# A change to a kernel

A Trainium2 kernel in Tile. Each change is traced through the code before it is run; then its result is given, and at the end why.

## The inputs

From the reference program:

~~~python
kernel_name = 'mk_xattn_seq_d4_seqx_r4_0c6d8c'
~~~

The reference program's inputs, by name, type and shape:

~~~text
x: float32 [2, 1024, 256]
ctx_1024: float32 [2, 77, 256]
mask_1xS2_bf0: bool [1, 77]
L0_xattn_norm1_scale: float32 [256]
L0_xattn_norm2_scale: float32 [256]
L0_xattn_Wq: float32 [256, 256]
L0_xattn_bq: float32 [256]
L0_xattn_Wk: float32 [256, 256]
L0_xattn_bk: float32 [256]
L0_xattn_Wv: float32 [256, 256]
L0_xattn_bv: float32 [256]
L0_xattn_Wz: float32 [256, 256]
L0_xattn_bz: float32 [256]
L0_xattn_Wgz: float32 [256, 256]
L0_xattn_bgz: float32 [256]
L0_xattn_Wgh: float32 [256, 256]
L0_xattn_bgh: float32 [256]
L0_xattn_Wg1: float32 [256, 64]
L0_xattn_bg1: float32 [64]
L0_xattn_Wg2: float32 [64, 256]
L0_xattn_bg2: float32 [256]
L0_xattn_Wgc1: float32 [256, 64]
L0_xattn_bgc1: float32 [64]
L0_xattn_Wgc2: float32 [64, 256]
L0_xattn_bgc2: float32 [256]
L0_xattn_Awq: float32 [256, 256]
L0_xattn_abq: float32 [256]
L0_xattn_Awk: float32 [256, 256]
L0_xattn_abk: float32 [256]
L0_xattn_Awv: float32 [256, 256]
L0_xattn_abv: float32 [256]
L0_xattn_Awo: float32 [256, 256]
L0_xattn_abo: float32 [256]
L0_xattn_Wf1: float32 [256, 1024]
L0_xattn_bf1: float32 [1024]
L0_xattn_Wf2: float32 [1024, 256]
L0_xattn_bf2: float32 [256]
L1_xattn_norm1_w: float32 [256]
L1_xattn_norm1_b: float32 [256]
L1_xattn_norm2_w: float32 [256]
L1_xattn_norm2_b: float32 [256]
L1_xattn_norm3_w: float32 [256]
L1_xattn_norm3_b: float32 [256]
L1_xattn_gamma1: float32 [256]
L1_xattn_gamma2: float32 [256]
L1_xattn_fc1_w: float32 [4, 256]
L1_xattn_fc1_b: float32 [4]
L1_xattn_fc2_w: float32 [256, 4]
L1_xattn_fc2_b: float32 [256]
L2_xattn_Wq: float32 [256, 256]
L2_xattn_bq: float32 [256]
L2_xattn_Wk: float32 [256, 256]
L2_xattn_bk: float32 [256]
L2_xattn_Wv: float32 [256, 256]
L2_xattn_bv: float32 [256]
L2_xattn_Wo: float32 [256, 256]
L2_xattn_ln_gamma: float32 [256]
L2_xattn_ln_beta: float32 [256]
L3_xattn_m_norm_w: float32 [256]
L3_xattn_in_proj_w: float32 [256, 1288]
L3_xattn_conv_w: float32 [768, 4]
L3_xattn_conv_b: float32 [768]
L3_xattn_dt_bias: float32 [8]
L3_xattn_A_log: float32 [8]
L3_xattn_D_skip: float32 [8]
L3_xattn_gnorm_w: float32 [512]
L3_xattn_out_proj_w: float32 [512, 256]
L3_xattn_ca_ln_w: float32 [256]
L3_xattn_ca_ln_b: float32 [256]
L3_xattn_Wq: float32 [256, 256]
L3_xattn_Wk: float32 [256, 256]
L3_xattn_Wv: float32 [256, 256]
L3_xattn_Wo: float32 [256, 256]
~~~

## The kernel

This version passes the check below. Parts that the changes do not touch are left out, as marked.

~~~python
import math
from contextlib import ExitStack
import concourse.bass as bass
import concourse.tile as tile
from concourse import mybir
from concourse._compat import with_exitstack
from concourse.masks import make_identity
F32 = mybir.dt.float32
U8 = mybir.dt.uint8
AF = mybir.ActivationFunctionType
ALU = mybir.AluOpType
AX = mybir.AxisListType
PSUM = bass.MemoryType.PSUM
P = 128
B = 2
T = 1024
D = 256
M = 77
NB = T // P
NG = B * NB
FF = 1024
DI = 512
NS = 128
HM = 8
GELU_C = math.sqrt(2.0 / math.pi)
VECS = [
# ... lines 27 to 30 left out
ROWS = [
# ... lines 32 to 34 left out
]
def _offsets(items):
    at, n = {}, 0
    for name, size in items:
        at[name] = (n, size)
        n += size
    return at, n
VOFF, NV = _offsets(VECS)
ROFF = [_offsets(r) for r in ROWS]
def bc(ap, axis, n):
    ap = ap.unsqueeze(axis)
    shape = list(ap.shape)
    shape[axis] = n
    return ap.to_broadcast(shape)
@with_exitstack
def tile_xattn_stack(ctx: ExitStack, tc: tile.TileContext, io):
    nc = tc.nc
    const = ctx.enter_context(tc.tile_pool(name="const", bufs=1))
    small = ctx.enter_context(tc.tile_pool(name="small", bufs=4))
    ident = const.tile([P, P], F32, name="ident")
    make_identity(nc, ident)
    onesrow = const.tile([1, B * P], F32, name="onesrow")
    nc.gpsimd.memset(onesrow, 1.0)
    neghalf = const.tile([P, NG], F32, name="neghalf")
    nc.gpsimd.memset(neghalf, -0.5)
    def head_mask(hd, name):
        n = P // hd
        m = const.tile([P, n], F32, name=name)
        nc.gpsimd.memset(m, 1.0)
        nc.gpsimd.affine_select(
            out=m, in_=m, pattern=[[-hd, n]], compare_op=ALU.is_ge, fill=0.0, base=0, channel_multiplier=1
        )
        nc.gpsimd.affine_select(
            out=m, in_=m, pattern=[[hd, n]], compare_op=ALU.is_ge, fill=0.0, base=hd - 1, channel_multiplier=-1
        )
        return m
    hmask = {32: head_mask(32, "hmask32"), 16: head_mask(16, "hmask16")}
    vec = const.tile([P, NV], F32, name="vec")
    nc.sync.dma_start(out=vec, in_=io["vecs"])
    def col(name, i=0):
        return vec[:, VOFF[name][0] + i : VOFF[name][0] + i + 1]
    rows = {}
    def load_rows(pool, i):
        at, n = ROFF[i]
        r = pool.tile([P, n], F32, name=f"rows{i}")
        nc.gpsimd.dma_start(out=r, in_=io[f"rows{i}"].to_broadcast([P, n]))
        for name, (o, size) in at.items():
            rows[name] = r[:, o : o + size]
    def row(name, p=P):
        return rows[name][:p]
    def weight(pool, name, k, n, eng=None):
        w = pool.tile([P, k, n], F32, name="w_" + name)
        (eng or nc.sync).dma_start(out=w, in_=io[name].rearrange("(k p) n -> p k n", p=P))
        return w
    X = const.tile([P, NG, D], F32, name="X")
    ctxT = const.tile([P, 2, B * M], F32, name="ctxT")
    hpre = const.tile([P, NG, 4], F32, name="hpre")
    def rsqrt(src, scale, eps, p, n, tag):
        v = small.tile([p, n], F32, name="rv_" + tag)
        nc.vector.tensor_scalar(v, src, scale, eps, ALU.mult, ALU.add)
        r = small.tile([p, n], F32, name="rr_" + tag)
        nc.gpsimd.tensor_tensor(r, v, neghalf[:p, :n], ALU.pow)
        return r
    def rms(x, n, width, eps, tag, scratch):
        ss = small.tile([P, n], F32, name="ss_" + tag)
        for i in range(n):
            nc.scalar.activation(scratch[:, i], x[:, i], AF.Square, accum_out=ss[:, i : i + 1])
        return rsqrt(ss, 1.0 / width, eps, P, n, tag)
    def layernorm(out, x, n, w, b, p, tag, tmp_pool):
        mv = small.tile([p, n, 2], F32, name="mv_" + tag)
        for i in range(n):
            st = small.tile([p, 6], F32, name="st_" + tag)
            nc.vector.bn_stats(st, x[:, i])
            nc.vector.bn_aggr(mv[:, i], st)
        rstd = rsqrt(mv[:, :, 1], 1.0, 1e-5, p, n, tag)
        nmr = small.tile([p, n], F32, name="nm_" + tag)
        nc.vector.scalar_tensor_tensor(nmr, mv[:, :, 0], -1.0, rstd, ALU.mult, ALU.mult)
        y = tmp_pool.tile([p, n, D], F32, name="lny_" + tag)
        for i in range(n):
            nc.vector.tensor_scalar(
                y[:, i], x[:, i], rstd[:, i : i + 1], nmr[:, i : i + 1], ALU.mult, ALU.add
            )
        nc.gpsimd.tensor_tensor(y, y, bc(w, 1, n), ALU.mult)
        nc.gpsimd.tensor_tensor(out, y, bc(b, 1, n), ALU.add)
    def keys_values(pool, ps, Wk, kb, Wv, vb, hd, tag):
        ng = D // hd // 4
        kT = pool.tile([P, 2, B, M], F32, name="kT_" + tag)
        kp = ps.tile([P, 2, B * M], F32, name="ps")
        for c in range(2):
            for k in range(2):
                nc.tensor.matmul(
                    kp[:, c], Wk[:, k, c * P : (c + 1) * P], ctxT[:, k], start=(k == 0), stop=(k == 1)
                )
        for c in range(2):
            flat = kT[:, c].rearrange("p b m -> p (b m)")
            if kb is None:
                nc.scalar.copy(flat, kp[:, c])
            else:
                nc.scalar.activation(flat, kp[:, c], AF.Identity, bias=col(kb, c))
        kbd = pool.tile([P, ng, B, 4, M], F32, name="kbd_" + tag)
        per_chunk = P // hd
        for g in range(ng):
            c, lo = divmod(4 * g, per_chunk)
            for b in range(B):
                nc.gpsimd.tensor_tensor(
                    kbd[:, g, b], bc(kT[:, c, b], 1, 4), bc(hmask[hd][:, lo : lo + 4], 2, M), ALU.mult
                )
        vp = ps.tile([P, B, D], F32, name="ps")
        for b in range(B):
            for k in range(2):
                nc.tensor.matmul(
                    vp[:M, b], ctxT[:, k, b * M : (b + 1) * M], Wv[:, k], start=(k == 0), stop=(k == 1)
                )
        vh = pool.tile([M, B, D], F32, name="vh_" + tag)
        if vb is None:
            nc.vector.tensor_copy(vh, vp[:M])
        else:
            nc.vector.tensor_tensor(vh, vp[:M], bc(row(vb, M), 1, B), ALU.add)
        return kbd, vh
    def attention(pool, ps, wide, lhsT, kv, b, hd, scale, mask=None):
        kbd, vh = kv
        nh = D // hd
        o_ps = ps.tile([P, nh, hd], F32, name="ps")
        rs = small.tile([P, nh], F32, name="att_rs")
        for gp in range(nh // 8):
            sc = wide.tile([P, 2, 512], F32, name="wide")
            for g in range(2):
                grp = 2 * gp + g
                nc.tensor.matmul(
                    sc[:, g, : 4 * M],
                    lhsT(4 * grp * hd // P),
                    kbd[:, grp, b].rearrange("p h m -> p (h m)"),
                    start=True,
                    stop=True,
                )
            s4 = sc[:, :, : 4 * M].rearrange("p g (h m) -> p g h m", m=M)
            es = pool.tile([P, 2, 4, M], F32, name="att_es")
            if mask is not None:
                keep, drop = mask
                es8 = es.rearrange("p g h m -> p (g h) m")
                for g in range(2):
                    nc.vector.tensor_tensor(es[:, g], s4[:, g], bc(keep, 1, 4), ALU.mult)
                nc.gpsimd.tensor_tensor(es8, es8, bc(drop, 1, 8), ALU.add)
                s4 = es
            mx = small.tile([P, 2, 4], F32, name="att_mx")
            nc.vector.tensor_reduce(mx, s4, AX.X, ALU.max)
            nc.vector.tensor_tensor(es, s4, bc(mx, 3, M), ALU.subtract)
            ef = es.rearrange("p g h m -> p (g h m)")
            nc.scalar.activation(ef, ef, AF.Exp, scale=(scale if mask is None else 1.0))
            sm = small.tile([P, 8], F32, name="att_sm")
            nc.vector.tensor_reduce(sm, es.rearrange("p g h m -> p (g h) m"), AX.X, ALU.add)
            nc.vector.reciprocal(rs[:, 8 * gp : 8 * gp + 8], sm)
            for g in range(2):
                pT = ps.tile([P, 4, P], F32, name="ps")
                for h in range(4):
                    nc.tensor.transpose(pT[:M, h], es[:, g, h], ident)
                pS = pool.tile([M, 4, P], F32, name="att_pS")
                nc.scalar.copy(pS, pT[:M])
                for h in range(4):
                    head = 8 * gp + 4 * g + h
                    nc.tensor.matmul(
                        o_ps[:, head],
                        pS[:, h],
                        vh[:, b, head * hd : (head + 1) * hd],
                        start=True,
                        stop=True,
                    )
        o = pool.tile([P, nh, hd], F32, name="att_o")
        nc.vector.tensor_tensor(o, o_ps, bc(rs, 2, hd), ALU.mult)
        of = o.rearrange("p h e -> p (h e)")
        oT_ps = ps.tile([P, 2, P], F32, name="ps")
        for k in range(2):
            nc.tensor.transpose(oT_ps[:, k], of[:, k * P : (k + 1) * P], ident)
        oT = pool.tile([P, 2, P], F32, name="att_oT")
        nc.scalar.copy(oT, oT_ps)
        return oT
    with ExitStack() as pa:
        w0 = pa.enter_context(tc.tile_pool(name="w0", bufs=1))
        wk2 = pa.enter_context(tc.tile_pool(name="wk2", bufs=2))
        wk1 = pa.enter_context(tc.tile_pool(name="wk1", bufs=1))
        step = pa.enter_context(tc.tile_pool(name="step", bufs=3))
        ps = pa.enter_context(tc.tile_pool(name="ps0", bufs=4, space=PSUM))
        wide = pa.enter_context(tc.tile_pool(name="wide0", bufs=1, space=PSUM))
        psz = pa.enter_context(tc.tile_pool(name="psz", bufs=2, space=PSUM))
        xb0 = wk2.tile([P, B, D], F32, name="xb", bufs=3)
        nc.sync.dma_start(out=xb0, in_=io["x"][:, 0:P, :].rearrange("b t d -> t b d"))
        ctx_t = w0.tile([M, B, D], F32, name="ctx_t")
# ... lines 222 to 224 left out
        Wk = weight(w0, "Wk", 2, D)
        Wg1 = w0.tile([P, 2, P], F32, name="Wg1")
        nc.gpsimd.memset(Wg1, 0.0)
        nc.sync.dma_start(out=Wg1[:, :, 0:64], in_=io["Wg1"].rearrange("(k p) n -> p k n", p=P))
        Wgc1 = w0.tile([P, 2, P], F32, name="Wgc1")
        nc.gpsimd.memset(Wgc1, 0.0)
        nc.sync.dma_start(out=Wgc1[:, :, 64:128], in_=io["Wgc1"].rearrange("(k p) n -> p k n", p=P))
        Wg2 = w0.tile([P, D], F32, name="Wg2")
        nc.gpsimd.memset(Wg2, 0.0)
        nc.sync.dma_start(out=Wg2[0:64], in_=io["Wg2"])
        Wgc2 = w0.tile([P, D], F32, name="Wgc2")
# ... lines 236 to 239 left out
        bgrow = w0.tile([1, 2 * D], F32, name="bgrow")
# ... lines 241 to 243 left out
        Awk = weight(w0, "Awk", 2, D)
        Awv = weight(w0, "Awv", 2, D)
        Awo = weight(w0, "Awo", 2, D)
        Wv = weight(w0, "Wv", 2, D)
        Wf1 = weight(w0, "Wf1", 2, FF)
        Wf2 = weight(w0, "Wf2", 8, D)
        fc1 = w0.tile([P, 2, 4], F32, name="fc1")
        nc.sync.dma_start(out=fc1, in_=io["fc1T"].rearrange("(k p) n -> p k n", p=P))
        hb = w0.tile([P, 6], F32, name="hb")
# ... lines 253 to 257 left out
        xbias = w0.tile([P, D], F32, name="xbias")
        nc.vector.scalar_tensor_tensor(xbias, row("bv"), 0.1, row("abo"), ALU.mult, ALU.add)
        gsum = w0.tile([1, D], F32, name="gsum")
        nc.vector.tensor_tensor(gsum, bgrow[:, 0:D], bgrow[:, D : 2 * D], ALU.add)
        def pre(j, xb):
            xn = wk1.tile([P, B, D], F32, name="xn")
# ... lines 264 to 266 left out
            tp = ps.tile([P, 2, B, P], F32, name="ps")
# ... lines 268 to 270 left out
            xnT = wk2.tile([P, 2, P, B], F32, name="xnT", bufs=3)
# ... lines 272 to 275 left out
            def project(W, src):
                pp = ps.tile([P, 2, P, B], F32, name="ps")
                for c in range(2):
                    for k in range(2):
                        nc.tensor.matmul(
                            pp[:, c], W[:, k, c * P : (c + 1) * P], src[:, k], start=(k == 0), stop=(k == 1)
                        )
                return pp
            zp = project(Wz, xnT)
            z = wk1.tile([P, 2, P, B], F32, name="z")
            hz = wk2.tile([P, P, 2, B], F32, name="hz")
# ... lines 287 to 291 left out
            kt = wk1.tile([P, 2, P, B], F32, name="kt")
            for c in range(2):
                nc.scalar.activation(kt[:, c], kp[:, c], AF.Identity, bias=col("bk", c))
            zg = psz.tile([P, P, 2, B], F32, name="zg")
# ... lines 296 to 306 left out
            gp = ps.tile([P, P * B], F32, name="ps")
# ... lines 308 to 310 left out
            u = wk1.tile([P, P * B], F32, name="gu")
            nc.scalar.activation(u, gp, AF.Identity, bias=col("bg"))
            gl = gelu2(u, P * B, "g")
            g1 = wk2.tile([P, P, 2, B], F32, name="g1")
            th = []
            for i, W in enumerate((Wg2, Wgc2)):
                sp = ps.tile([P, 2, P, B], F32, name="ps")
                tt = wk1.tile([P, P, 2, B], F32, name=f"th{i}")
# ... lines 319 to 331 left out
            q = wk1.tile([P, 2, P, B], F32, name="q")
# ... lines 333 to 335 left out
            qh = wk2.tile([P, 2, P, B], F32, name="qh", bufs=3)
# ... lines 337 to 339 left out
        def gelu2(u, n, tag):
            w = wk2.tile([P, n], F32, name="gw_" + tag)
            nc.scalar.activation(w, u, AF.Square)
            nc.vector.tensor_scalar(w, w, 0.044715, 1.0, ALU.mult, ALU.add)
            nc.gpsimd.tensor_tensor(w, w, u, ALU.mult)
            nc.scalar.activation(w, w, AF.Tanh, scale=GELU_C)
            nc.vector.scalar_tensor_tensor(w, w, 1.0, u, ALU.add, ALU.mult)
            return w
        def scan(h, h_prev, hz, g1, zg):
            for t in range(P):
# ... lines 350 to 355 left out
                d = step.tile([P, 2, B], F32, name="sd")
                r = step.tile([P, 2, B], F32, name="sr")
                th = step.tile([P, 2, B], F32, name="sth")
                m = step.tile([P, 2, B], F32, name="sm")
# ... lines 360 to 366 left out
        cp = ps.tile([P, 2, B, M], F32, name="ps")
# ... lines 368 to 372 left out
        kv0 = keys_values(w0, ps, Awk, "abk", Awv, "abv", 32, "0")
        nxT = w0.tile([P, 2, B, M], F32, name="nxT")
        nf = w0.tile([M, B, 4], F32, name="nf")
        with tc.tile_pool(name="kw", bufs=1) as kw:
            nx = kw.tile([M, B, D], F32, name="nx")
            layernorm(nx, ctx_t, B, row("n1w", M), row("n1b", M), M, "c", kw)
            nxT_ps = ps.tile([P, 2, B, M], F32, name="ps")
            for k in range(2):
# ... lines 381 to 383 left out
            nf_ps = ps.tile([P, B, 4], F32, name="ps")
# ... lines 385 to 388 left out
        def post(j, xb, xnT, h, qh):
            xp = wk1.tile([P, B, D], F32, name="xp")
            nc.gpsimd.tensor_tensor(xp, xb, bc(xbias, 1, B), ALU.add)
            xr = wk2.tile([P, B, D], F32, name="xr")
            for b in range(B):
                oT = attention(
                    wk2, ps, wide, lambda c, b=b: qh[:, c, :, b], kv0, b, 32, 1.0 / math.sqrt(32.0)
                )
                cps = ps.tile([P, D], F32, name="ps")
# ... lines 398 to 407 left out
            xn = wk1.tile([P, B, D], F32, name="xn2")
# ... lines 409 to 411 left out
            tp = ps.tile([P, 2, B, P], F32, name="ps")
# ... lines 413 to 415 left out
            xT = wk1.tile([P, 2, B, P], F32, name="x2T")
            for k in range(2):
                nc.scalar.activation(xT[:, k], tp[:, k], AF.Copy, scale=col("n2", k))
            gT = wk1.tile([P, 4, 2, B, P], F32, name="gT")
            for f2 in range(4):
                fp = ps.tile([P, 2, B * P], F32, name="ps")
# ... lines 422 to 428 left out
                u = wk2.tile([P, 2, B * P], F32, name="fu")
# ... lines 430 to 433 left out
                w = wk2.tile([P, 2 * B * P], F32, name="fw")
# ... lines 435 to 440 left out
            for b in range(B):
                op = ps.tile([P, D], F32, name="ps")
# ... lines 443 to 447 left out
            tq = ps.tile([P, 2, B, P], F32, name="ps")
# ... lines 449 to 451 left out
            nT = wk1.tile([P, 2, B, P], F32, name="nT")
            nc.scalar.copy(nT, tq)
            sc = ps.tile([P, B, M], F32, name="ps")
# ... lines 455 to 457 left out
            mx = small.tile([P, B], F32, name="c_mx")
            nc.vector.tensor_reduce(mx, sc, AX.X, ALU.max)
            es = wk1.tile([P, B, M], F32, name="c_es")
            nc.vector.tensor_tensor(es, sc, bc(mx, 2, M), ALU.subtract)
            nc.scalar.activation(es, es, AF.Exp, scale=1.0 / 16.0)
            sm = small.tile([P, B], F32, name="c_sm")
            nc.vector.tensor_reduce(sm, es, AX.X, ALU.add)
            rs = small.tile([P, B], F32, name="c_rs")
            nc.vector.reciprocal(rs, sm)
            pT = ps.tile([P, B, P], F32, name="ps")
            for b in range(B):
                nc.tensor.transpose(pT[:M, b], es[:, b], ident)
            pS = wk1.tile([M, B, P], F32, name="c_pS")
            nc.scalar.copy(pS, pT[:M])
            hp = ps.tile([P, B, 4], F32, name="ps")
# ... lines 473 to 478 left out
        h_prev = w0.tile([P, 2, B], F32, name="h0")
# ... lines 480 to 482 left out
        for j in range(NB):
            xb, xnT, hz, g1, zg, qh = cur
            h = wk2.tile([P, P, 2, B], F32, name="h")
            with tc.high_priority():
                h_prev = scan(h, h_prev, hz, g1, zg)
            if j + 1 < NB:
                xn_ = wk2.tile([P, B, D], F32, name="xb", bufs=3)
# ... lines 490 to 497 left out
    w3 = ctx.enter_context(tc.tile_pool(name="w3", bufs=1))
# ... lines 499 to 501 left out
    Wq3 = weight(w3, "L3Wq", 2, D, nc.gpsimd)
    Wo3 = weight(w3, "L3Wo", 2, D, nc.gpsimd)
    Wk3 = weight(w3, "L3Wk", 2, D, nc.gpsimd)
    Wv3 = weight(w3, "L3Wv", 2, D, nc.gpsimd)
    for k in range(4):
        nc.gpsimd.tensor_scalar(Wout[:, k], Wout[:, k], col("gn", k), None, ALU.mult)
    with ExitStack() as pb:
        w1 = pb.enter_context(tc.tile_pool(name="w1", bufs=1))
        wk2 = pb.enter_context(tc.tile_pool(name="wkb", bufs=2))
        ps = pb.enter_context(tc.tile_pool(name="psb", bufs=4, space=PSUM))
        wide = pb.enter_context(tc.tile_pool(name="wideb", bufs=2, space=PSUM))
        kv3 = keys_values(w3, ps, Wk3, None, Wv3, None, 32, "3")
        load_rows(w1, 1)
        fc2 = w1.tile([5, D], F32, name="fc2")
        nc.sync.dma_start(out=fc2, in_=io["fc2a"])
        Wq2 = weight(w1, "L2Wq", 2, D)
        Wo2 = weight(w1, "L2Wo", 2, D)
        kv2 = keys_values(
            w1, ps, weight(w1, "L2Wk", 2, D), "k2b", weight(w1, "L2Wv", 2, D), "v2b", 16, "2"
        )
        hg = w1.tile([P, NG, 5], F32, name="hg")
        nc.vector.memset(hg, 1.0)
        nc.scalar.activation(hg[:, :, 0:4], hpre, AF.Gelu)
        hT = w1.tile([5, NG, P], F32, name="hT")
        for q4 in range(NG // 4):
            tp = ps.tile([P, 4, P], F32, name="ps")
            for i in range(4):
                nc.tensor.transpose(tp[:5, i], hg[:, 4 * q4 + i], ident)
            nc.vector.tensor_copy(hT[:, 4 * q4 : 4 * q4 + 4], tp[:5])
        cross = w1.tile([P, NG, D], F32, name="cross")
        ncr = w1.tile([P, NG, D], F32, name="ncr")
        ncT = w1.tile([P, 2, NG, P], F32, name="ncT")
        for g in range(0, NG, 2):
            cp = ps.tile([P, 2, D], F32, name="ps")
            for i in range(2):
                nc.tensor.matmul(cp[:, i], hT[:, g + i], fc2, start=True, stop=True)
            nc.scalar.copy(cross[:, g : g + 2], cp)
            layernorm(ncr[:, g : g + 2], cross[:, g : g + 2], 2, row("n3w"), row("n3b"), P, "n", wk2)
            tp = ps.tile([P, 2, 2, P], F32, name="ps")
# ... lines 541 to 544 left out
        def self_attention(g):
            b = g // NB
            sc = wide.tile([P, 2, 512], F32, name="wide")
            for half in range(2):
                for k in range(2):
                    lo = b * NB + half * 4
                    nc.tensor.matmul(
                        sc[:, half], ncT[:, k, g], ncT[:, k, lo : lo + 4].rearrange("p g t -> p (g t)"),
                        start=(k == 0), stop=(k == 1),
                    )
            scf = sc.rearrange("p a n -> p (a n)")
            mx = small.tile([P, 1], F32, name="s_mx")
            nc.vector.tensor_reduce(mx, scf, AX.X, ALU.max)
            nm = small.tile([P, 1], F32, name="s_nm")
            nc.vector.tensor_scalar(nm, mx, -1.0 / 16.0, None, ALU.mult)
            es = wk2.tile([P, NB, P], F32, name="s_es")
            sm = small.tile([P, 1], F32, name="s_sm")
            nc.scalar.activation(
                es.rearrange("p g t -> p (g t)"), scf, AF.Exp, scale=1.0 / 16.0, bias=nm, accum_out=sm
            )
            rs = small.tile([P, 1], F32, name="s_rs")
            nc.vector.reciprocal(rs, sm)
            pS = wk2.tile([P, NB, P], F32, name="s_pS")
            for half in range(2):
                pT = ps.tile([P, 4, P], F32, name="ps")
                for i in range(4):
                    nc.tensor.transpose(pT[:, i], es[:, 4 * half + i], ident)
                if half == 0:
                    nc.scalar.copy(pS[:, 0:4], pT)
                else:
                    nc.vector.tensor_copy(pS[:, 4:8], pT)
            op = ps.tile([P, D], F32, name="ps")
            for kt in range(NB):
                nc.tensor.matmul(op, pS[:, kt], ncr[:, b * NB + kt], start=(kt == 0), stop=(kt == NB - 1))
            a = wk2.tile([P, D], F32, name="s_a")
            nc.vector.scalar_tensor_tensor(a, op, rs, row("ga1"), ALU.mult, ALU.mult)
            nc.gpsimd.tensor_tensor(a, a, cross[:, g], ALU.add)
            nc.gpsimd.tensor_tensor(a, a, row("ga2"), ALU.mult)
            nc.gpsimd.tensor_tensor(X[:, g], X[:, g], a, ALU.add)
        def channels(src, k_scale, g0, dst):
            for k in range(2):
                tp = ps.tile([P, 4, P], F32, name="ps")
                for i in range(4):
                    nc.tensor.transpose(tp[:, i], src(g0 + i)[:, k * P : (k + 1) * P], ident)
                if k_scale is not None:
                    nc.scalar.activation(dst[:, k], tp, AF.Copy, scale=col(k_scale, k))
                elif k == 0:
                    nc.scalar.copy(dst[:, k], tp)
                else:
                    nc.vector.tensor_copy(dst[:, k], tp)
        def layer2(g0):
            xT = wk2.tile([P, 2, 4, P], F32, name="l2xT")
            channels(lambda g: X[:, g], None, g0, xT)
            qT = wk2.tile([P, 2, 4, P], F32, name="l2qT")
            for c in range(2):
                qp = ps.tile([P, 4 * P], F32, name="ps")
                for k in range(2):
                    nc.tensor.matmul(
                        qp, Wq2[:, k, c * P : (c + 1) * P], xT[:, k].rearrange("p g t -> p (g t)"),
                        start=(k == 0), stop=(k == 1),
                    )
                nc.scalar.activation(
                    qT[:, c].rearrange("p g t -> p (g t)"), qp, AF.Identity, bias=col("q2b", c)
                )
            for i in range(4):
                g = g0 + i
                oT = attention(wk2, ps, wide, lambda c, i=i: qT[:, c, i], kv2, g // NB, 16, 0.25)
                op = ps.tile([P, D], F32, name="ps")
                for k in range(2):
                    nc.tensor.matmul(op, oT[:, k], Wo2[:, k], start=(k == 0), stop=(k == 1))
                xa = wk2.tile([P, 1, D], F32, name="l2x")
                nc.vector.tensor_tensor(xa[:, 0], op, X[:, g], ALU.add)
                layernorm(X[:, g : g + 1], xa, 1, row("ln2g"), row("ln2b"), P, "l2", wk2)
        for g in range(NG):
            self_attention(g)
            if g % 4 == 3:
                layer2(g - 3)
    with ExitStack() as pc:
        big = pc.enter_context(tc.tile_pool(name="big", bufs=1))
        tri = big.tile([P, P], F32, name="tri")
# ... lines 625 to 628 left out
        low = big.tile([P, P], F32, name="low")
# ... lines 630 to 633 left out
        ones = big.tile([P, P], F32, name="ones")
        nc.gpsimd.memset(ones, 1.0)
        mu8 = big.tile([P, M], U8, name="mu8")
        nc.sync.dma_start(out=mu8, in_=io["mask"].to_broadcast([P, M]))
        drop = big.tile([P, M], F32, name="drop")
        keep = big.tile([P, M], F32, name="keep")
        att_scale = 1.0 / math.sqrt(32.0)
# ... lines 641 to 643 left out
        conv = big.tile([P, 6, B, T], F32, name="conv")
        sz = big.tile([P, NG, DI], F32, name="sz")
        dt = big.tile([P, NG, HM], F32, name="dt")
        adt = big.tile([P, NG, HM], F32, name="adt")
        ecum = big.tile([P, NG, HM], F32, name="ecum")
        etot = big.tile([P, NG, HM], F32, name="etot")
        eend = big.tile([P, NG, HM], F32, name="eend")
        flat = lambda t: t.rearrange("p g h -> p (g h)")
        with ExitStack() as pd:
            wkc = pd.enter_context(tc.tile_pool(name="wkc", bufs=2))
            ps = pd.enter_context(tc.tile_pool(name="psc", bufs=7, space=PSUM))
            ps1 = pd.enter_context(tc.tile_pool(name="psd", bufs=1, space=PSUM))
            dtp = ps1.tile([P, NG, HM], F32, name="dtp")
            for b in range(B):
                xT = wkc.tile([P, 2, NB, P], F32, name="mxT", bufs=1)
                for h4 in range(2):
                    g0 = b * NB + 4 * h4
                    xn = wkc.tile([P, 4, D], F32, name="mxn")
# ... lines 662 to 664 left out
                    for k in range(2):
                        tp = ps.tile([P, 4, P], F32, name="ps")
# ... lines 667 to 669 left out
                for ct in range(6):
                    xpad = wkc.tile([P, 3 + T], F32, name="xpad")
                    nc.gpsimd.memset(xpad[:, 0:3], 0.0)
                    for h4 in range(2):
                        cp = ps.tile([P, 4 * P], F32, name="ps")
# ... lines 675 to 690 left out
                for i in range(NB):
                    g = b * NB + i
                    zp = ps.tile([P, DI], F32, name="ps")
# ... lines 694 to 700 left out
            v = wkc.tile([P, NG, HM], F32, name="sp_v", bufs=1)
            nc.vector.tensor_tensor(v, dtp, bc(row("dtb"), 1, NG), ALU.add)
            e = wkc.tile([P, NG, HM], F32, name="sp_e", bufs=1)
            nc.vector.scalar_tensor_tensor(e, v, -1.0, v, ALU.mult, ALU.max)
            nc.scalar.activation(flat(e), flat(e), AF.Exp, scale=-1.0)
            u1 = wkc.tile([P, NG, HM], F32, name="sp_u", bufs=1)
            nc.vector.tensor_scalar(u1, e, 1.0, None, ALU.add)
            lg = wkc.tile([P, NG, HM], F32, name="sp_l", bufs=1)
            nc.scalar.activation(flat(lg), flat(u1), AF.Ln)
            w = wkc.tile([P, NG, HM], F32, name="sp_w", bufs=1)
# ... lines 711 to 716 left out
            nA = small.tile([P, HM], F32, name="nA")
            nc.scalar.activation(nA, row("alog"), AF.Exp)
            nc.vector.scalar_tensor_tensor(adt, dt, -1.0, bc(nA, 1, NG), ALU.mult, ALU.mult)
            for lhsT, dst in ((tri, ecum), (ones, etot), (low, eend)):
                sp = ps.tile([P, NG * HM], F32, name="ps")
                nc.tensor.matmul(sp, lhsT, flat(adt), start=True, stop=True)
                nc.scalar.activation(flat(dst), sp, AF.Exp)
        wk = pc.enter_context(tc.tile_pool(name="wkd", bufs=2))
        ps = pc.enter_context(tc.tile_pool(name="pse", bufs=4, space=PSUM))
        wide = pc.enter_context(tc.tile_pool(name="widee", bufs=2, space=PSUM))
        heads = lambda t: t.rearrange("p (h e) -> p h e", h=HM)
        state = [big.tile([NS, DI], F32, name=f"state{b}") for b in range(B)]
        for b in range(B):
            nc.gpsimd.memset(state[b], 0.0)
        def mamba(b, i):
            g = b * NB + i
            S = state[b]
            tok = slice(i * P, (i + 1) * P)
            BT = conv[:, 4, b, tok]
            CT = conv[:, 5, b, tok]
            xp = ps.tile([P, DI], F32, name="ps")
            for c in range(4):
                nc.tensor.transpose(xp[:, c * P : (c + 1) * P], conv[:, c, b, tok], ident)
            u = wk.tile([P, DI], F32, name="m_u")
            nc.vector.tensor_tensor(heads(u), heads(xp), bc(dt[:, g], 2, 64), ALU.mult)
            y = wk.tile([P, DI], F32, name="m_y")
            nc.vector.tensor_tensor(heads(y), heads(xp), bc(row("dsk"), 2, 64), ALU.mult)
            bp = ps.tile([P, 2, P], F32, name="ps")
            nc.tensor.transpose(bp[:, 0], BT, ident)
            nc.tensor.matmul(bp[:, 1], BT, CT, start=True, stop=True)
            Bt = wk.tile([P, NS], F32, name="m_B")
            nc.scalar.copy(Bt, bp[:, 0])
            GT = wk.tile([P, P], F32, name="m_G")
            nc.vector.tensor_tensor(GT, bp[:, 1], tri, ALU.mult)
            mv = wk.tile([P, HM, P], F32, name="m_mv", bufs=1)
            nc.gpsimd.tensor_tensor(mv, bc(tri, 1, HM), bc(adt[:, g], 2, P), ALU.mult)
            L = wk.tile([P, HM, P], F32, name="m_L")
            lp = wide.tile([P, 2, 512], F32, name="wide")
# ... lines 755 to 762 left out
            ip = ps.tile([P, DI], F32, name="ps")
            nc.tensor.matmul(ip, CT, S, start=True, stop=True)
            t1 = wk.tile([P, DI], F32, name="m_t1")
            nc.vector.tensor_tensor(heads(t1), heads(ip), bc(ecum[:, g], 2, 64), ALU.mult)
            nc.gpsimd.tensor_tensor(y, y, t1, ALU.add)
            yp = ps.tile([P, DI], F32, name="ps")
# ... lines 769 to 773 left out
            uw = wk.tile([P, DI], F32, name="m_uw")
            nc.gpsimd.tensor_tensor(heads(uw), heads(u), bc(eend[:, g], 2, 64), ALU.mult)
            sp = ps.tile([P, DI], F32, name="ps")
# ... lines 777 to 779 left out
            nc.gpsimd.tensor_tensor(y, y, sz[:, g], ALU.mult)
            rstd = rms(y.unsqueeze(1), 1, DI, 1e-5, "y", uw.unsqueeze(1))
            nc.vector.tensor_scalar(y, y, rstd, None, ALU.mult)
            tp = ps.tile([P, 4, P], F32, name="ps")
            for c in range(4):
                nc.tensor.transpose(tp[:, c], y[:, c * P : (c + 1) * P], ident)
            yT = wk.tile([P, 4, P], F32, name="m_yT")
            nc.scalar.copy(yT, tp)
            op = ps.tile([P, D], F32, name="ps")
# ... lines 789 to 791 left out
        def cross_attention(b, i):
            g = b * NB + i
            xl = wk.tile([P, 1, D], F32, name="c_xl")
            layernorm(xl, X[:, g : g + 1], 1, row("lng"), row("lnb"), P, "x3", wk)
            tp = ps.tile([P, 2, P], F32, name="ps")
            for k in range(2):
                nc.tensor.transpose(tp[:, k], xl[:, 0, k * P : (k + 1) * P], ident)
            xT = wk.tile([P, 2, P], F32, name="c_xT")
            nc.scalar.copy(xT, tp)
            qp = ps.tile([P, 2, P], F32, name="ps")
            for c in range(2):
                for k in range(2):
                    nc.tensor.matmul(
                        qp[:, c], Wq3[:, k, c * P : (c + 1) * P], xT[:, k], start=(k == 0), stop=(k == 1)
                    )
            qT = wk.tile([P, 2, P], F32, name="c_qT")
            nc.scalar.copy(qT, qp)
            oT = attention(wk, ps, wide, lambda c: qT[:, c], kv3, b, 32, att_scale, (keep, drop))
            op = ps.tile([P, D], F32, name="ps")
            for k in range(2):
                nc.tensor.matmul(op, oT[:, k], Wo3[:, k], start=(k == 0), stop=(k == 1))
            xo = wk.tile([P, D], F32, name="c_xo")
            nc.vector.tensor_tensor(xo, op, X[:, g], ALU.add)
            nc.sync.dma_start(out=io["out"][b, i * P : (i + 1) * P, :], in_=xo)
        for i in range(NB):
            for b in range(B):
                mamba(b, i)
                cross_attention(b, i)
def _pack(inp):
    import numpy as np
    a = {k: np.asarray(v) for k, v in inp.items()}
    def cols(v):
        return v.reshape(-1, P).T
    l0, l1, l2, l3 = ("L%d_xattn_" % i for i in range(4))
    vecs = {
        "n1": cols(a[l0 + "norm1_scale"]), "bq": cols(a[l0 + "bq"]), "bk": cols(a[l0 + "bk"]),
        "bz": cols(a[l0 + "bz"]), "bg": cols(np.concatenate([a[l0 + "bg1"], a[l0 + "bgc1"]])),
        "bg2": cols(a[l0 + "bg2"]), "bgc2": cols(a[l0 + "bgc2"]), "abq": cols(a[l0 + "abq"]),
        "abk": cols(a[l0 + "abk"]), "n2": cols(a[l0 + "norm2_scale"]), "bf1": cols(a[l0 + "bf1"]),
        "q2b": cols(a[l2 + "bq"]), "k2b": cols(a[l2 + "bk"]), "mn": cols(a[l3 + "m_norm_w"]),
        "cb": cols(a[l3 + "conv_b"]),
        "cw": a[l3 + "conv_w"].reshape(6, P, 4).transpose(1, 0, 2).reshape(P, 24),
        "gn": cols(a[l3 + "gnorm_w"]),
    }
    rows = {
        "abo": a[l0 + "abo"], "bv": a[l0 + "bv"], "abv": a[l0 + "abv"], "bf2": a[l0 + "bf2"],
        "v2b": a[l2 + "bv"],
        "n1w": a[l1 + "norm1_w"], "n1b": a[l1 + "norm1_b"], "n2w": a[l1 + "norm2_w"],
        "n2b": a[l1 + "norm2_b"], "n3w": a[l1 + "norm3_w"], "n3b": a[l1 + "norm3_b"],
        "ga1": a[l1 + "gamma1"], "ga2": a[l1 + "gamma2"],
        "ln2g": a[l2 + "ln_gamma"], "ln2b": a[l2 + "ln_beta"],
        "lng": a[l3 + "ca_ln_w"], "lnb": a[l3 + "ca_ln_b"],
        "dtb": a[l3 + "dt_bias"], "alog": a[l3 + "A_log"], "dsk": a[l3 + "D_skip"],
        "f1b": a[l1 + "fc1_b"],
    }
    out = {
        "x": a["x"], "ctx": a["ctx_1024"], "mask": a["mask_1xS2_bf0"].view(np.uint8),
        "vecs": np.concatenate([vecs[n] for n, _ in VECS], axis=1),
        **{f"rows{i}": np.concatenate([rows[n] for n, _ in r])[None, :] for i, r in enumerate(ROWS)},
        "bgates": np.concatenate([a[l0 + "bgz"], a[l0 + "bgh"]])[None, :],
        "fc1T": a[l1 + "fc1_w"].T, "fc2a": np.concatenate([a[l1 + "fc2_w"].T, a[l1 + "fc2_b"][None, :]]),
        "in_proj": a[l3 + "in_proj_w"], "out_proj": a[l3 + "out_proj_w"],
    }
    for n in ("Wq", "Wk", "Wv", "Wz", "Wgz", "Wgh", "Wg1", "Wg2", "Wgc1", "Wgc2",
              "Awq", "Awk", "Awv", "Awo", "Wf1", "Wf2"):
        out[n] = a[l0 + n]
    for n in ("Wq", "Wk", "Wv", "Wo"):
        out["L2" + n] = a[l2 + n]
        out["L3" + n] = a[l3 + n]
    return {k: np.ascontiguousarray(v) for k, v in out.items()}
def kernel(**inputs):
# ... lines 863 to 866 left out
    for name, a in _pack(inputs).items():
        arrays[f"in_{name}"] = a
        io[name] = nc.dram_tensor(f"in_{name}", a.shape, mybir.dt.from_np(a.dtype), kind="ExternalInput").ap()
    io["out"] = nc.dram_tensor("out_dram", (B, T, D), F32, kind="ExternalOutput").ap()
# ... lines 871 to 875 left out
~~~

## The check

Each version is built for the chip and then run in the instruction-level simulator with its race detector on. The run must end, and the outputs must be finite and agree with the reference within bounds. A version can fail by a data race, a semaphore race, a deadlock, NaN or inf, wrong values, a read of memory that it has not written, or a refusal by the build. The simulator fills memory that was never written with NaN and refuses most reads of bytes that still belong to an earlier tile. Tile gives a tile its slot at its first write; tiles of one tag take their slots in the order in which the code first writes them, while other ready work may be reordered; a deadlock over slots is found when the kernel is built. The race detector takes semaphore waits and drains, with what follows from them, as order. Queue order serves between TensorE's matmuls and transposes, except in the row-tile case below; on another engine it does not order a compute instruction's write after an earlier compute instruction's read, whatever the distance. It also counts as data races, when nothing orders them, two engines on one PSUM bank and 32-partition quadrant, reads included; two matmuls from different row tiles of one tiling mode into one bank and quadrant; and two Pool instructions in which different Q7 cores both read or both write the same 16 partitions, the cores being counted from each operand's start partition. A wait on an engine's compute instruction covers its earlier compute instructions. Most reads of SBUF or PSUM bytes last written under another tensor's name are refused, padding included.

## Change 1, to the kernel above

~~~diff
--- before.py
+++ after.py
@@ -46,6 +46,21 @@
     shape = list(ap.shape)
     shape[axis] = n
     return ap.to_broadcast(shape)
+def interleave(jobs, width):
+    waiting, active, ended = list(jobs), [], set()
+    while waiting or active:
+        for job in list(waiting):
+            if len(active) >= width:
+                break
+            if all(x in ended for x in job[2]):
+                waiting.remove(job)
+                active.append(job)
+        for job in list(active):
+            try:
+                next(job[1])
+            except StopIteration:
+                active.remove(job)
+                ended.add(job[0])
 @with_exitstack
 def tile_xattn_stack(ctx: ExitStack, tc: tile.TileContext, io):
     nc = tc.nc
@@ -154,8 +169,7 @@
     def attention(pool, ps, wide, lhsT, kv, b, hd, scale, mask=None):
         kbd, vh = kv
         nh = D // hd
-        o_ps = ps.tile([P, nh, hd], F32, name="ps")
-        rs = small.tile([P, nh], F32, name="att_rs")
+        o = pool.tile([P, nh, hd], F32, name="att_o")
         for gp in range(nh // 8):
             sc = wide.tile([P, 2, 512], F32, name="wide")
             for g in range(2):
@@ -179,34 +193,40 @@
             mx = small.tile([P, 2, 4], F32, name="att_mx")
             nc.vector.tensor_reduce(mx, s4, AX.X, ALU.max)
             nc.vector.tensor_tensor(es, s4, bc(mx, 3, M), ALU.subtract)
+            yield
             ef = es.rearrange("p g h m -> p (g h m)")
             nc.scalar.activation(ef, ef, AF.Exp, scale=(scale if mask is None else 1.0))
             sm = small.tile([P, 8], F32, name="att_sm")
             nc.vector.tensor_reduce(sm, es.rearrange("p g h m -> p (g h) m"), AX.X, ALU.add)
-            nc.vector.reciprocal(rs[:, 8 * gp : 8 * gp + 8], sm)
+            rs = small.tile([P, 8], F32, name="att_rs")
+            nc.vector.reciprocal(rs, sm)
+            yield
+            pS = pool.tile([M, 2, 4, P], F32, name="att_pS")
             for g in range(2):
                 pT = ps.tile([P, 4, P], F32, name="ps")
                 for h in range(4):
                     nc.tensor.transpose(pT[:M, h], es[:, g, h], ident)
-                pS = pool.tile([M, 4, P], F32, name="att_pS")
-                nc.scalar.copy(pS, pT[:M])
-                for h in range(4):
-                    head = 8 * gp + 4 * g + h
-                    nc.tensor.matmul(
-                        o_ps[:, head],
-                        pS[:, h],
-                        vh[:, b, head * hd : (head + 1) * hd],
-                        start=True,
-                        stop=True,
-                    )
-        o = pool.tile([P, nh, hd], F32, name="att_o")
-        nc.vector.tensor_tensor(o, o_ps, bc(rs, 2, hd), ALU.mult)
+                nc.scalar.copy(pS[:, g], pT[:M])
+            yield
+            o_ps = ps.tile([P, 8, hd], F32, name="ps")
+            for h in range(8):
+                head = 8 * gp + h
+                nc.tensor.matmul(
+                    o_ps[:, h],
+                    pS[:, h // 4, h % 4],
+                    vh[:, b, head * hd : (head + 1) * hd],
+                    start=True,
+                    stop=True,
+                )
+            nc.vector.tensor_tensor(o[:, 8 * gp : 8 * gp + 8], o_ps, bc(rs, 2, hd), ALU.mult)
+            yield
         of = o.rearrange("p h e -> p (h e)")
         oT_ps = ps.tile([P, 2, P], F32, name="ps")
         for k in range(2):
             nc.tensor.transpose(oT_ps[:, k], of[:, k * P : (k + 1) * P], ident)
         oT = pool.tile([P, 2, P], F32, name="att_oT")
         nc.scalar.copy(oT, oT_ps)
+        yield
         return oT
     with ExitStack() as pa:
         w0 = pa.enter_context(tc.tile_pool(name="w0", bufs=1))
@@ -390,9 +410,9 @@
             xp = wk1.tile([P, B, D], F32, name="xp")
             nc.gpsimd.tensor_tensor(xp, xb, bc(xbias, 1, B), ALU.add)
             xr = wk2.tile([P, B, D], F32, name="xr")
-            for b in range(B):
-                oT = attention(
-                    wk2, ps, wide, lambda c, b=b: qh[:, c, :, b], kv0, b, 32, 1.0 / math.sqrt(32.0)
+            def mix(b):
+                oT = yield from attention(
+                    wk2, ps, wide, lambda c: qh[:, c, :, b], kv0, b, 32, 1.0 / math.sqrt(32.0)
                 )
                 cps = ps.tile([P, D], F32, name="ps")
                 for k in range(2):
@@ -405,6 +425,7 @@
                         start=False, stop=(k == 1), skip_group_check=True,
                     )
                 nc.vector.tensor_tensor(xr[:, b], cps, xp[:, b], ALU.add)
+            interleave([(b, mix(b), ()) for b in range(B)], B)
             xn = wk1.tile([P, B, D], F32, name="xn2")
             rstd = rms(xr, B, D, 1e-6, "r", xn)
             for b in range(B):
@@ -557,6 +578,7 @@
             nc.vector.tensor_reduce(mx, scf, AX.X, ALU.max)
             nm = small.tile([P, 1], F32, name="s_nm")
             nc.vector.tensor_scalar(nm, mx, -1.0 / 16.0, None, ALU.mult)
+            yield
             es = wk2.tile([P, NB, P], F32, name="s_es")
             sm = small.tile([P, 1], F32, name="s_sm")
             nc.scalar.activation(
@@ -564,6 +586,7 @@
             )
             rs = small.tile([P, 1], F32, name="s_rs")
             nc.vector.reciprocal(rs, sm)
+            yield
             pS = wk2.tile([P, NB, P], F32, name="s_pS")
             for half in range(2):
                 pT = ps.tile([P, 4, P], F32, name="ps")
@@ -573,9 +596,11 @@
                     nc.scalar.copy(pS[:, 0:4], pT)
                 else:
                     nc.vector.tensor_copy(pS[:, 4:8], pT)
+                yield
             op = ps.tile([P, D], F32, name="ps")
             for kt in range(NB):
                 nc.tensor.matmul(op, pS[:, kt], ncr[:, b * NB + kt], start=(kt == 0), stop=(kt == NB - 1))
+            yield
             a = wk2.tile([P, D], F32, name="s_a")
             nc.vector.scalar_tensor_tensor(a, op, rs, row("ga1"), ALU.mult, ALU.mult)
             nc.gpsimd.tensor_tensor(a, a, cross[:, g], ALU.add)
@@ -592,9 +617,11 @@
                     nc.scalar.copy(dst[:, k], tp)
                 else:
                     nc.vector.tensor_copy(dst[:, k], tp)
-        def layer2(g0):
+        queries = {}
+        def layer2_queries(g0):
             xT = wk2.tile([P, 2, 4, P], F32, name="l2xT")
             channels(lambda g: X[:, g], None, g0, xT)
+            yield
             qT = wk2.tile([P, 2, 4, P], F32, name="l2qT")
             for c in range(2):
                 qp = ps.tile([P, 4 * P], F32, name="ps")
@@ -606,19 +633,25 @@
                 nc.scalar.activation(
                     qT[:, c].rearrange("p g t -> p (g t)"), qp, AF.Identity, bias=col("q2b", c)
                 )
-            for i in range(4):
-                g = g0 + i
-                oT = attention(wk2, ps, wide, lambda c, i=i: qT[:, c, i], kv2, g // NB, 16, 0.25)
-                op = ps.tile([P, D], F32, name="ps")
-                for k in range(2):
-                    nc.tensor.matmul(op, oT[:, k], Wo2[:, k], start=(k == 0), stop=(k == 1))
-                xa = wk2.tile([P, 1, D], F32, name="l2x")
-                nc.vector.tensor_tensor(xa[:, 0], op, X[:, g], ALU.add)
-                layernorm(X[:, g : g + 1], xa, 1, row("ln2g"), row("ln2b"), P, "l2", wk2)
-        for g in range(NG):
-            self_attention(g)
-            if g % 4 == 3:
-                layer2(g - 3)
+            queries[g0] = qT
+        def layer2(g):
+            i = g % 4
+            qT = queries[g - i]
+            oT = yield from attention(wk2, ps, wide, lambda c: qT[:, c, i], kv2, g // NB, 16, 0.25)
+            op = ps.tile([P, D], F32, name="ps")
+            for k in range(2):
+                nc.tensor.matmul(op, oT[:, k], Wo2[:, k], start=(k == 0), stop=(k == 1))
+            xa = wk2.tile([P, 1, D], F32, name="l2x")
+            nc.vector.tensor_tensor(xa[:, 0], op, X[:, g], ALU.add)
+            yield
+            layernorm(X[:, g : g + 1], xa, 1, row("ln2g"), row("ln2b"), P, "l2", wk2)
+        jobs = []
+        for g0 in range(0, NG, 4):
+            four = range(g0, g0 + 4)
+            jobs += [(("self", g), self_attention(g), ()) for g in four]
+            jobs.append((("q", g0), layer2_queries(g0), [("self", g) for g in four]))
+            jobs += [(("l2", g), layer2(g), [("q", g0)]) for g in four]
+        interleave(jobs, 4)
     with ExitStack() as pc:
         big = pc.enter_context(tc.tile_pool(name="big", bufs=1))
         tri = big.tile([P, P], F32, name="tri")
@@ -748,6 +781,7 @@
             nc.scalar.copy(Bt, bp[:, 0])
             GT = wk.tile([P, P], F32, name="m_G")
             nc.vector.tensor_tensor(GT, bp[:, 1], tri, ALU.mult)
+            yield
             mv = wk.tile([P, HM, P], F32, name="m_mv", bufs=1)
             nc.gpsimd.tensor_tensor(mv, bc(tri, 1, HM), bc(adt[:, g], 2, P), ALU.mult)
             L = wk.tile([P, HM, P], F32, name="m_L")
@@ -760,31 +794,37 @@
                 L.rearrange("p h t -> p (h t)"), lp.rearrange("p a n -> p (a n)"), AF.Exp
             )
             nc.gpsimd.tensor_tensor(L, L, bc(GT, 1, HM), ALU.mult)
+            yield
             ip = ps.tile([P, DI], F32, name="ps")
             nc.tensor.matmul(ip, CT, S, start=True, stop=True)
             t1 = wk.tile([P, DI], F32, name="m_t1")
             nc.vector.tensor_tensor(heads(t1), heads(ip), bc(ecum[:, g], 2, 64), ALU.mult)
             nc.gpsimd.tensor_tensor(y, y, t1, ALU.add)
+            yield
             yp = ps.tile([P, DI], F32, name="ps")
             for h in range(HM):
                 nc.tensor.matmul(
                     yp[:, h * 64 : (h + 1) * 64], L[:, h], u[:, h * 64 : (h + 1) * 64], start=True, stop=True
                 )
             nc.vector.tensor_tensor(y, yp, y, ALU.add)
+            yield
             uw = wk.tile([P, DI], F32, name="m_uw")
             nc.gpsimd.tensor_tensor(heads(uw), heads(u), bc(eend[:, g], 2, 64), ALU.mult)
             sp = ps.tile([P, DI], F32, name="ps")
             nc.tensor.matmul(sp, Bt, uw, start=True, stop=True)
             nc.gpsimd.tensor_tensor(heads(S), heads(S), bc(etot[:, g], 2, 64), ALU.mult)
             nc.vector.tensor_tensor(S, sp, S, ALU.add)
+            yield
             nc.gpsimd.tensor_tensor(y, y, sz[:, g], ALU.mult)
             rstd = rms(y.unsqueeze(1), 1, DI, 1e-5, "y", uw.unsqueeze(1))
             nc.vector.tensor_scalar(y, y, rstd, None, ALU.mult)
+            yield
             tp = ps.tile([P, 4, P], F32, name="ps")
             for c in range(4):
                 nc.tensor.transpose(tp[:, c], y[:, c * P : (c + 1) * P], ident)
             yT = wk.tile([P, 4, P], F32, name="m_yT")
             nc.scalar.copy(yT, tp)
+            yield
             op = ps.tile([P, D], F32, name="ps")
             for c in range(4):
                 nc.tensor.matmul(op, yT[:, c], Wout[:, c], start=(c == 0), stop=(c == 3))
@@ -793,11 +833,13 @@
             g = b * NB + i
             xl = wk.tile([P, 1, D], F32, name="c_xl")
             layernorm(xl, X[:, g : g + 1], 1, row("lng"), row("lnb"), P, "x3", wk)
+            yield
             tp = ps.tile([P, 2, P], F32, name="ps")
             for k in range(2):
                 nc.tensor.transpose(tp[:, k], xl[:, 0, k * P : (k + 1) * P], ident)
             xT = wk.tile([P, 2, P], F32, name="c_xT")
             nc.scalar.copy(xT, tp)
+            yield
             qp = ps.tile([P, 2, P], F32, name="ps")
             for c in range(2):
                 for k in range(2):
@@ -806,17 +848,19 @@
                     )
             qT = wk.tile([P, 2, P], F32, name="c_qT")
             nc.scalar.copy(qT, qp)
-            oT = attention(wk, ps, wide, lambda c: qT[:, c], kv3, b, 32, att_scale, (keep, drop))
+            yield
+            oT = yield from attention(wk, ps, wide, lambda c: qT[:, c], kv3, b, 32, att_scale, (keep, drop))
             op = ps.tile([P, D], F32, name="ps")
             for k in range(2):
                 nc.tensor.matmul(op, oT[:, k], Wo3[:, k], start=(k == 0), stop=(k == 1))
             xo = wk.tile([P, D], F32, name="c_xo")
             nc.vector.tensor_tensor(xo, op, X[:, g], ALU.add)
             nc.sync.dma_start(out=io["out"][b, i * P : (i + 1) * P, :], in_=xo)
+        jobs = []
         for i in range(NB):
-            for b in range(B):
-                mamba(b, i)
-                cross_attention(b, i)
+            jobs += [(("m", b, i), mamba(b, i), [("m", b, i - 1)] if i else []) for b in range(B)]
+            jobs += [(("a", b, i), cross_attention(b, i), [("m", b, i)]) for b in range(B)]
+        interleave(jobs, 4)
 def _pack(inp):
     import numpy as np
     a = {k: np.asarray(v) for k, v in inp.items()}
~~~

### Trace

1. The hunks in order.
- `interleave`: a Python driver that admits up to `width` generators and advances each active one by one `next` per pass.
- `attention`: becomes a generator with yields. `o` is created early. `rs` is now [P, 8] per `gp`. `att_pS` grows from [M, 4, P] to [M, 2, 4, P]. `o_ps` is now [P, 8, hd] per `gp`, in tag `ps`.
- `post`: `mix(b)` under `interleave(..., B)`.
- `self_attention`: yields after `nm`, after `rs`, after each `half`, and after the `op` matmuls.
- `layer2`: split into `layer2_queries` and a per-g `layer2`, run with width 4. Dependencies go by job name.
- `mamba` and `cross_attention`: yields, width 4, each mamba depending on the previous one of its batch.

2. `interleave`, first passes of the middle phase. The `jobs` list starts with ("self", 0) to ("self", 3), all with dependencies `()`, then ("q", 0) and so on. The admission loop takes self 0, 1, 2, 3 and breaks at `len(active) >= width`. Each pass then runs `next` once per job in that order, so the four jobs stay at the same stage: the traced order is stage 1 of jobs 0 to 3, stage 2 of jobs 0 to 3, and so on.

3. Generator semantics. Does any caller still call `attention` as a plain function? `mix`, `layer2` and `cross_attention` all use `yield from`, and `return oT` supplies the value. `mamba` and `cross_attention` appear only in job lists. The lambda in `mix` reads `b`, a parameter of that call. In `layer2`, `queries[g - i]` is read at the first `next`, after ("q", g0) has ended. Closed.

4. `attention` indices. Heads 8*gp + h with h = 0..7; `pS[:, h // 4, h % 4]` matches `nc.scalar.copy(pS[:, g], pT[:M])` for g = 0, 1. `o[:, 8 * gp : 8 * gp + 8]` is covered fully by one trip for hd = 32 (nh = 8) and two for hd = 16 (nh = 16). `o_ps` holds 8 × 32 × 4 = 1024 bytes at most, inside one bank. Values and operands are legal.

5. Space. `att_pS` goes from 2048 to 4096 bytes per buffer, two buffers, so 4 KiB more per pool. Part of the pools is left out, so the total cannot be formed; the growth is small.

6. `post` with width 2. Can two `mix` jobs stick? `wide0` has one slot: `sc` of b = 1 waits for the subtract of b = 0, which needs only `att_es` and `att_mx`. `att_es`, `att_pS` and `att_o` have two slots for two jobs. The four `pT` tiles are each freed by a copy into a `pS` that has a slot, so `o_ps` gets its own. Part of `mix` is left out; the printed part closes.

7. `self_attention`, stage 1 and 2 for jobs 0 to 3. The pool `wkb` has `bufs=2`, so `s_es` and `s_pS` have two slots each; `psb` has 4 slots of `ps` and `wideb` 2 slots of `wide`. Stage 1 writes `sc0`, `sc1`; `sc2` needs `sc0` free, which comes after the Exp of job 0 in stage 2. That Exp is ready, as it needs only `s_es` slot 0, so other work passes and `sc2` follows. Small tags have 4 slots for 4 jobs. Stage 1 closes.

8. Stage 2 writes `es0` and `es1` into the two `s_es` slots. `es2` is first written by job 2's Exp, so it needs `es0` or `es1` released. When is `es0` released? Its last readers are `nc.tensor.transpose(pT[:, i], es[:, 4 * half + i], ident)` for half = 1, since half 0 reads only blocks 0 to 3. The same holds for `es1`.

9. Where does half 1 stand in the traced order? The added `yield` is indented inside `for half in range(2)`, so half 0 of all four jobs precedes half 1 of job 0. First writes of tag `ps` are therefore: pT0 half 0, pT1 half 0, pT2 half 0, pT3 half 0, pT0 half 1, pT1 half 1, and so on. Tiles of one tag are first written in that order.

10. Can the chain move at pT2 half 0? Its first write is the transpose of `es2` blocks 0 to 3. That needs `es2` written, which needs an `s_es` slot. The slots are held by `es0` and `es1` until pT0 half 1 or pT1 half 1 is written. Both of those stand behind pT2 half 0 in tag `ps`. The number of free `ps` slots does not matter: two are free here, but the order bars pT0 half 1 from going first. The cycle is es2 → release of es0 → pT0 half 1 → pT2 half 0 → es2.

11. Could reordering break it? Other ready work may be moved, but both edges of this cycle are fixed: the slot count of `s_es` and the first-write order of `ps`. The old loop finished one `self_attention` before tracing the next, so half 1 of a job always preceded half 0 of the next and the cycle was absent.

12. The layer 2 jobs, briefly. With four at one stage, pT of jobs 2 and 3 (four tiles, all four `ps` slots) wait to be copied into `att_pS` slots held by jobs 0 and 1. Those are released by the `o_ps` matmuls, whose `ps` slot comes after those four tiles. This is a second cycle, later in the code.

13. The last phase: with two mambas and two attentions active, `bufs=2` per tag fits the two jobs of a kind more closely; it lies after the stoppage and `mamba` is partly left out.

14. Weighing. No data race or wrong value shows in the printed lines. The cycle of step 10 holds on every schedule for the first four self-attention jobs, and a slot deadlock is found when the kernel is built, before any simulation. The forecast is a deadlock over the two `s_es` slots and the `ps` order.

Verdict before the run: it deadlocks (chance of passing: 4 in 100).

### Result

The version deadlocked.

~~~text
DeadlockException: Deadlock detected!
Tile s_es_16644 (needed by I-16646, InstActivation from kernel.py::584) is waiting for a slot of tag 's_es' (without tag= or offset=, a tile's tag is its name) of pool 'wkb' (bufs=2); all of that tag's slots are held by s_es_16634, s_es_16639.
Tile wide_16775 (needed by I-16776, InstMatmult from kernel.py::572) is waiting for a slot of tag 'wide' (without tag= or offset=, a tile's tag is its name) of pool 'wideb' (bufs=2); all of that tag's slots are held by wide_16616, wide_16625.
If the tiles on a line above must be live at the same time, raise bufs= for their tag or give some of them another tag.
[cut]
~~~

## Trying a fix

Step 10 found it: `s_es_16634` and `s_es_16639` are es0 and es1, `s_es_16644` is es2. By their order, `wide_16616` and `wide_16625` are sc2 and sc3, blocking `wide_16775`. In this phase at most two self-attention jobs may overlap at one stage with `bufs=2`; a width of 2 also removes step 12's cycle.

~~~diff
--- before.py
+++ after.py
@@ -652,5 +652,5 @@
             jobs.append((("q", g0), layer2_queries(g0), [("self", g) for g in four]))
             jobs += [(("l2", g), layer2(g), [("q", g0)]) for g in four]
-        interleave(jobs, 4)
+        interleave(jobs, 2)
     with ExitStack() as pc:
         big = pc.enter_context(tc.tile_pool(name="big", bufs=1))
~~~

At width 2 each job holds at most one tile of any `wkb` or `wideb` tag across a `yield`, and in `psb` only `op`, so every first write finds a slot freed by earlier code. A `qT` is read out before the second one after it. No space is added. The last phase keeps width 4: two mambas and two attentions with unfinished tiles fit two slots. Left-out lines and the unseen space total are the remaining risk. Chance of passing: 88 in 100.

The patched version passed the check.

The patched version passed the check, so the build now finds an order for its slots; it was not run on a chip. The patch cures the fault. It gives up overlap of three or four jobs in the middle phase, where two still interleave. The last phase passed at width 4, unchanged. That the cycle of step 12 was there at width 4 rests on the recount, since no run tested it alone. The left-out lines were named only as a risk.

## Why change 1 failed

A slot is freed only by the last use of its tile, and the stated check has tiles of one tag first written in code order. A first write may stand in the code before the use that frees its slot, if that use can still go first: `sc2` got its slot this way, from the Exp of job 0. It must not be that the freeing use itself waits on that first write, as the `ps` order made the half 1 transposes of `es0` and `es1` wait on `es2`. Before the change, each `self_attention` was traced to its end before the next began, so the last uses of `es0` stood before the first write of `es2`.

On a chip. The build stops while the instructions are being ordered, so no program exists and nothing reaches a chip.

The trace in hindsight. Steps 8 to 10 decided it. Step 10's "two are free here" is wrong: the half 0 copies of jobs 0 and 1 have `s_pS` slots, so all four `ps` slots can be free; the cycle stands. Step 13's "two mambas and two attentions active" does not always hold: a mamba takes 8 `next` calls and a cross attention 9, so in one pass of every 17 four attentions are active. The two older ones end in that pass before the newer ones write a tile, and the patched version passed with it. The second cycle, in step 12, recounts correctly, but no run showed it. Step 5 rightly formed no space total, as part of the pools is left out.

To carry over. When sequential blocks are interleaved stage by stage, compare the number of active jobs with `bufs` of each tile that lives across a yield, and check whether its release sits behind another job's tile in the first-write order of a shared tag.
